# A change to a kernel

A Trainium2 kernel in raw Bass. Each change is traced through the code before it is run; then its result is given, and at the end why.

## The inputs

The reference program's inputs, by name, type and shape:

~~~text
x: float32 [6250, 128]
src: int32 [100000]
dst: int32 [100000]
edge_attr_32: float32 [100000, 32]
L0_gnn_l0_W0: float32 [128, 128]
L0_gnn_l0_b0: float32 [128]
L0_gnn_l0_W1: float32 [128, 128]
L0_gnn_l0_b1: float32 [128]
L0_gnn_l0_mbn_g: float32 [128]
L0_gnn_l0_mbn_b: float32 [128]
L0_gnn_l0_bn_g: float32 [128]
L0_gnn_l0_bn_b: float32 [128]
L0_gnn_l1_W0: float32 [128, 128]
L0_gnn_l1_b0: float32 [128]
L0_gnn_l1_W1: float32 [128, 128]
L0_gnn_l1_b1: float32 [128]
L0_gnn_l1_mbn_g: float32 [128]
L0_gnn_l1_mbn_b: float32 [128]
L0_gnn_l1_bn_g: float32 [128]
L0_gnn_l1_bn_b: float32 [128]
L1_gnn_W_self: float32 [4, 128, 128]
L1_gnn_W_neigh: float32 [4, 128, 128]
L1_gnn_bias: float32 [4, 128]
L2_gnn_W_message: float32 [128, 160]
L2_gnn_W_node: float32 [128, 128]
L2_gnn_W1: float32 [128, 256]
L2_gnn_b1: float32 [128]
L2_gnn_ln1_g: float32 [128]
L2_gnn_ln1_b: float32 [128]
L2_gnn_W2: float32 [128, 128]
L2_gnn_b2: float32 [128]
L2_gnn_ln2_g: float32 [128]
L2_gnn_ln2_b: float32 [128]
L2_gnn_ln_g: float32 [128]
L2_gnn_ln_b: float32 [128]
L3_gnn_W1: float32 [128, 128]
L3_gnn_b1: float32 [128]
L3_gnn_W2: float32 [128, 128]
L3_gnn_b2: float32 [128]
~~~

## The kernel

This version passes the check below. Parts that the changes do not touch are left out, as marked.

~~~python
from contextlib import ExitStack
import concourse.bass as bass
from concourse import mybir
F32 = mybir.dt.float32
F16 = mybir.dt.float16
BF16 = mybir.dt.bfloat16
I32 = mybir.dt.int32
ALU = mybir.AluOpType
ACT = mybir.ActivationFunctionType
AX = mybir.AxisListType.X
P = 128
D = 128
N = 6250
E = 100000
DE = 32
EPS = 1e-5
SRC_W = 128
NS = -(-N // SRC_W)
US = 7
NP = NS * SRC_W
STRIP = US * SRC_W
NU = NP // STRIP
HALF = STRIP // 2
assert NP == NU * STRIP
COLS = 784
LASTP = E // COLS
LASTC = E - LASTP * COLS
FULLP = 112
FAR = 8000
BIG = float(1 << 20)
WD = 4
NWG = 13
NWIN = NWG * P
NKEY = NS * WD
NBATCH = 8
NBW = 14
NBE = 7
NHALF = 2 * NU
NQUAD = NBATCH * NBW // 4
NSUP = 196
PIECE = NSUP // (2 * NHALF)
ELEFT = 48
EWIN = 128
assert NHALF * NBATCH * NBW * WD == NP and NSUP == 2 * NHALF * PIECE and NSUP * 512 == P * COLS
LN_SCALE = 12
CH = HALF
NCH = NP // CH
LASTCH = N - (NCH - 1) * CH
class Sem:
    def __init__(self, handle):
        self.h = handle
        self.base = 0
    def at(self, value):
        return self.base + value
    def due(self, value):
        return not isinstance(value, int) or self.base + value > 0
def cols(c, w=CH):
    return bass.ds(c * w, w)
def chunk_pairs(eng, body):
    with eng.Fori(0, NCH // 2) as q:
        for b in range(2):
            body(q * 2 + b, b)
class Core:
    def __init__(self, nc, ctx):
        self.nc = nc
        self.ctx = ctx
        self.sems = {}
        self.n = 0
    def sem(self, name):
        if name not in self.sems:
            self.sems[name] = Sem(self.ctx.enter_context(self.nc.semaphore(name)))
        return self.sems[name]
    def next(self):
        self.n += 1
        return self.n
    def advance(self, **totals):
        for name, n in totals.items():
# ... lines 78 to 84 stand in the diff
            g = nc.gpsimd
            g.iota(k.iota[:, :], [[1, 256]], base=0, channel_multiplier=0, allow_small_or_imprecise_dtypes=True)
            for m in (k.id16, k.idb, k.idf):
                g.memset(m[:, :], 0.0).then_inc(fill.h, 1)
# ... lines 89 to 102 stand in the diff
            g.affine_select(out=k.tri[:, :], in_=k.tri[:, :], compare_op=ALU.is_gt, fill=0.0, base=0,
                            pattern=[[-1, P]], channel_multiplier=1)
def find_windows(k, src, dst, small):
    nc = k.nc
    ctx = k.ctx
    with ExitStack() as own:
        def sb(name, shape, dt):
            return own.enter_context(nc.sbuf_tensor(name, shape, dt))
        def ps(name, shape, dt):
            return own.enter_context(nc.psum_tensor(name, shape, dt))
        pairs = sb("pairs", [P, COLS, 2], I32)
        first = sb("first", [P, 1], F32)
        starts = sb("starts", [P, NWG], F32)
        ones = sb("ones_w", [P, 1], F32)
        full = sb("full", [P, P], F32)
        firsts = sb("firsts", [P, P], F32)
        junk = sb("junk_w", [P, NWG * P], F32)
        count = sb("count", [P, 2, NWG], F32)
        rowf = sb("rowf", [P, NWG], F32)
        rowi = sb("rowi", [P, NWG], I32)
        rows = sb("rows_w", [P, NWG, COLS], I32)
        off = sb("off", [P, NWG], F32)
        offi = sb("offi", [P, NWG], I32)
        wins = sb("wins", [P, NWG, 2 * P], I32)
        low = sb("low", [P, NWG, P], I32)
        high = sb("high", [P, NWG, P], I32)
        dl = sb("dl", [P, NWG, P], F32)
        away = sb("away", [P, NWG, P], F32)
        lowf = sb("lowf", [P, NWG, P], F32)
        loc = sb("loc", [P, 3, NWG, P], BF16)
        seen = sb("seen", [P, 2], F32)
        verdict = sb("verdict", [P, 4], F32)
        n_spill = sb("n_spill", [1, 1], I32)
        edge = sb("edge", [P, COLS], I32)
        zeros = sb("zeros_w", [P, 2 * P], I32)
        chunk = sb("chunk", [NSUP // 2, 2, P, 4], I32)
        chunk0 = sb("chunk0", [NSUP // 2, 2], F32)
        cdl = sb("cdl", [NSUP // 2, 2, P * 4], F32)
        caway = sb("caway", [NSUP // 2, 2 * P * 4], F32)
        cloc = sb("cloc", [NSUP // 2, 2, 4, P], BF16)
        fb = ps("fb", [P, 512], F32)
        tot = ps("tot", [P, 512], F32)
        turned = [ps(f"turned{i}", [P, 1024], BF16) for i in range(4)]
        e_in, e_pads, e_out = k.sem("e_in"), k.sem("e_pads"), k.sem("e_out")
        iotas, chain, row_in = k.sem("iotas"), k.sem("w_chain"), k.sem("w_rows")
        firsts_T, rows_ok, offs_ok = k.sem("firsts_T"), k.sem("rows_ok"), k.sem("offs_ok")
        win_in, loc_ok, loc_T, loc_out = k.sem("win_in"), k.sem("loc_ok"), k.sem("loc_T"), k.sem("loc_out")
        row_got = [k.sem(f"row_got{b}") for b in range(4)]
        chunk_in, n_out, seen_ok, summed = k.sem("chunk_in"), k.sem("n_out"), k.sem("seen_ok"), k.sem("seen_sum")
        pair_ok, edge_ok, spill_out = k.sem("pair_ok"), k.sem("edge_ok"), k.sem("spill_out")
        si = sb("si", [P, COLS], I32)
        di = sb("di", [P, COLS], I32)
        table = k.edge_pairs.rearrange("(p c) t -> p (c t)", c=COLS)
        flat = k.edge_pairs.rearrange("(a b) t -> a (b t)", b=P)
        with nc.Block() as block:
            @block.sync
            def _(sp):
                sp.wait_ge(e_pads.h, e_pads.at(2))
                for a, t in ((dst, di), (src, si)):
                    for p0, p1 in ((0, FULLP), (FULLP, LASTP)):
                        sp.dma_start(t[p0:p1, :], a[p0 * COLS:p1 * COLS].rearrange("(p c) -> p c", c=COLS)
                                     ).then_inc(e_in.h, 16)
                    sp.dma_start(t[LASTP:P, 0:LASTC], a[LASTP * COLS:E].rearrange("(p c) -> p c", p=1)
                                 ).then_inc(e_in.h, 16)
                sp.wait_ge(e_in.h, e_in.at(96))
                sp.dma_start(k.spill_dst, di[:, :]).then_inc(e_out.h, 16)
                sp.wait_ge(pair_ok.h, pair_ok.at(2))
                sp.dma_start(table, pairs[:, :, :].rearrange("p c t -> p (c t)")).then_inc(e_out.h, 16)
                sp.wait_ge(e_out.h, e_out.at(32))
                sp.sem_inc(row_in.h, 1)
                sp.dma_start(chunk[:, :, :, :].rearrange("q g p i -> q g (p i)"),
                             k.spill_dst.rearrange("p c -> (p c)").rearrange("(g q e) -> q g e", g=2, e=512)
                             ).then_inc(chunk_in.h, 16)
                sp.dma_start(k.spill_src, si[:, :]).then_inc(spill_out.h, 16)
                sp.wait_ge(edge_ok.h, edge_ok.at(1))
                sp.dma_start(k.spill_edge, edge[:, :]).then_inc(spill_out.h, 16)
                for to, a, loaded in small:
                    sp.dma_start(to, a).then_inc(loaded.h, 16)
                sp.wait_ge(n_out.h, n_out.at(1))
                sp.dma_start(k.spill_n, n_spill[:, :]).then_inc(spill_out.h, 16)
                sp.wait_ge(spill_out.h, spill_out.at(48))
            @block.gpsimd
            def _(pool):
                g = nc.gpsimd
                g.iota(starts[:, :], [[WD * P, NWG]], base=0, channel_multiplier=WD,
                       allow_small_or_imprecise_dtypes=True).then_inc(iotas.h, 1)
                g.iota(chunk0[:, :], [[32 * (NSUP // 2), 2]], base=-ELEFT, channel_multiplier=32,
                       allow_small_or_imprecise_dtypes=True).then_inc(iotas.h, 1)
                g.memset(full[:, :], 1.0).then_inc(iotas.h, 1)
                g.iota(edge[:, :], [[1, COLS]], base=0, channel_multiplier=COLS).then_inc(edge_ok.h, 1)
# ... lines 193 to 196 left out
                for i in range(NWG):
                    g.indirect_dma_start(out=rows[:, i, :], out_offset=None, in_=k.spill_dst,
# ... lines 199 to 206 left out
            def _(dve):
# ... lines 208 to 232 left out
                for g in range(2):
                    ins = V.tensor_scalar(cdl[:, g, :], chunk[:, g, :, :].rearrange("q p i -> q (p i)"),
                                          chunk0[:, g:g + 1], None, ALU.subtract)
# ... lines 236 to 244 left out
                for i in range(NWG):
                    if i % 4 == 0:
                        dve.wait_ge(row_got[i // 4].h, row_got[i // 4].at(16 * min(4, NWG - i)))
                    link(V.scalar_tensor_tensor(junk[:, 0:COLS], rows[:, i, :], starts[:, i:i + 1],
# ... lines 249 to 258 left out
                link(V.tensor_tensor(dl[:, :, :], both[:, :, :, 1],
                                     starts[:, :].unsqueeze(2).to_broadcast([P, NWG, P]), ALU.subtract))
# ... lines 261 to 271 left out
                link(V.tensor_scalar(verdict[:, 0:2], tot[:, 0:2], float(E), None, ALU.not_equal))
# ... lines 273 to 301 left out
            def _(act):
                A = nc.scalar
                act.wait_ge(loc_T.h, loc_T.at(1))
                for g in range(2):
                    for i in range(4):
                        ins = A.activation(
                            k.edge_loc[:, g * (NSUP // 2):(g + 1) * (NSUP // 2), i, :],
                            turned[0][:, (4 * g + i) * P:(4 * g + i) * P + NSUP // 2].unsqueeze(2
                                ).to_broadcast([P, NSUP // 2, 2]), ACT.Copy)
                ins.then_inc(loc_out.h, 1)
                for n, to in enumerate((k.win_block, k.win_key, k.win_low)):
                    for piece, w in ((0, 8), (1, NWG - 8)):
                        act.wait_ge(loc_T.h, loc_T.at(2 + 2 * n + piece))
                        A.activation(to[:, piece * 8 * P:(piece * 8 + w) * P, :],
                                     turned[(1 + 2 * n + piece) % 4][:, 0:w * P].unsqueeze(2
                                         ).to_broadcast([P, w * P, 2]), ACT.Copy).then_inc(loc_out.h, 1)
def build_tables(k, ea):
    nc = k.nc
    NEA = 3 * DE + 1
    with ExitStack() as own:
        def sb(name, shape, dt):
            return own.enter_context(nc.sbuf_tensor(name, shape, dt))
        def ps(name, shape, dt):
            return own.enter_context(nc.psum_tensor(name, shape, dt))
        S = sb("S", [P, 2, NBW, SRC_W], BF16)
# ... lines 327 to 340 left out
        hots, batch_used, filled, moved = k.sem("hots"), k.sem("batch_used"), k.sem("filled"), k.sem("moved_q")
# ... lines 342 to 353 left out
        with nc.Block() as block:
            @block.sync
            def _(sp):
# ... lines 357 to 374 left out
                for h in range(NHALF):
# ... lines 376 to 380 left out
                    sp.wait_ge(moved.h, moved.at((h + 1) * NQUAD))
# ... lines 382 to 396 left out
            def _(pool):
# ... lines 398 to 400 left out
                def piece(h, b, first, more=0):
# ... lines 402 to 416 left out
                    g.tensor_tensor(r, f, hi, ALU.subtract).then_inc(chain.h, 1)
# ... lines 418 to 422 left out
                    g.tensor_tensor(lo, r, mid, ALU.subtract).then_inc(split.h, 1)
# ... lines 424 to 431 left out
            def _(dve):
                V = nc.vector
                V.memset(zeros[:, :], 0.0).then_inc(set_.h, 1)
                def hot(to, iota, at, n, w):
                    return V.tensor_tensor(
                        to.rearrange("p n (c t) -> p n c t", t=2),
                        iota.rearrange("p (c t) -> p c t", t=2).unsqueeze(1).to_broadcast([P, n, w // 2, 2]),
                        at.unsqueeze(2).to_broadcast([P, n, w // 2, 2]), ALU.is_equal)
                def body(s, b, first):
                    h = s * 2 + b
                    for j in range(NBATCH):
# ... lines 443 to 449 left out
                        V.tensor_tensor(Bk[:, q, :, :],
                                        k.iota[:, 0:NS].unsqueeze(1).to_broadcast([P, NBW, NS]),
                                        k.win_block[:, at, 0:1].to_broadcast([P, NBW, NS]),
                                        ALU.is_equal)
# ... lines 454 to 462 left out
            def _(act):
                A = nc.scalar
                def read_ea(h, b, s, n=HALF):
# ... lines 466 to 468 left out
                    A.activation(sums[:, b, 0:n], eab[b][0:NEA, 0:n], ACT.Copy).then_inc(ea_read.h, 1)
                def body(s, b, first):
# ... lines 471 to 473 left out
                    for q in range(NQUAD):
                        act.wait_ge(filled.h, filled.at(h * NQUAD + q + 1))
                        A.activation(
                            stage[:, b, :, q * 4 * WD:(q + 1) * 4 * WD].rearrange("p b (w d) -> p w b d", d=WD),
                            pair[q % 2][:, :].rearrange("p (t c) -> p t c", t=2)[:, :, 0:2 * NKEY].rearrange(
                                "p t (w b d) -> p t w b d", w=2, d=WD), ACT.Copy).then_inc(moved.h, 1)
# ... lines 480 to 486 left out
            def _(pe):
# ... lines 488 to 490 left out
                def body(s, b, first):
# ... lines 492 to 495 left out
                    for j in range(NBATCH):
# ... lines 497 to 499 left out
                        for i in range(NBW):
                            w = j * NBW + i
                            quad = w // 4
                            if w % 4 == 0 and not (first and b == 0 and quad < 2):
                                pe.wait_ge(moved.h, moved.at(h * NQUAD + quad - 1))
# ... lines 505 to 534 left out
def find_factors(k):
# ... lines 536 to 538 left out
    rows = [k.factors[i].rearrange("(p c) -> p c", c=P) for i in range(3)]
    with nc.Block() as block:
        @block.sync
        def _(sp):
# ... lines 543 to 545 left out
            for i in range(3):
                sp.wait_ge(deg_step.h, deg_step.at(4 + i))
                sp.dma_start(rows[i], deg[:, i, :]).then_inc(fac_out.h, 16)
            sp.wait_ge(fac_out.h, fac_out.at(48))
        @block.gpsimd
        def _(pool):
            pool.wait_ge(deg_in.h, deg_in.at(32))
            nc.gpsimd.affine_select(out=deg[:, 0, :], in_=deg[:, 0, :], compare_op=ALU.is_ge, fill=1.0, base=N - 1,
                                    pattern=[[-1, P]], channel_multiplier=-P).then_inc(deg_step.h, 1)
# ... lines 555 to 570 left out
    k.advance(deg_in=32, deg_step=6, deg_root=1, fac_out=48)
def small_loads(k, w):
# ... lines 573 to 576 left out
    turned = [("msg", w["L2_gnn_W_message"][:, 0:D]), ("node", w["L2_gnn_W_node"]),
              ("up_h", w["L2_gnn_W1"][:, 0:D]), ("up_m", w["L2_gnn_W1"][:, D:2 * D]), ("down", w["L2_gnn_W2"])]
# ... lines 579 to 591 left out
    loads += [(k.raw_e[:, i * DE:(i + 1) * DE], w["L2_gnn_W_message"][:, D:D + DE], w_in) for i in range(3)]
    loads += [(k.W[name], a, w_in) for name, a in straight]
    k.w_in = 16 * len(loads)
    loads += [(k.rows[i:i + 1, :], a.rearrange("(a f) -> a f", a=1), v_in) for i, a in enumerate(vectors)]
    return loads
X_PART = (NS - 1) // 4
def start_x(k, x):
# ... lines 599 to 601 left out
    rowsn = k.B[:, :].rearrange("p (b f) -> p b f", f=D)
    with nc.Block() as block:
        @block.vector
        def _(dve):
            nc.vector.memset(k.B[:, full * D:NP], 0.0).then_inc(x_pad.h, 1)
# ... lines 607 to 614 left out
def turn_x(k):
    nc = k.nc
    x_T, x_copied, x_in = k.sem("x_T"), k.sem("x_copied"), [k.sem(f"x_in{i}") for i in range(4)]
    rowsn = k.B[:, :].rearrange("p (b f) -> p b f", f=D)
    NGRP = -(-NS // 4)
    with nc.Block() as block:
        @block.tensor
        def _(pe):
            for g in range(NGRP):
                if 4 * g % X_PART == 0 and 4 * g < NS - 1:
                    part = 4 * g // X_PART
                    pe.wait_ge(x_in[part].h, x_in[part].at(32 if part == 3 else 16))
                if g >= 4:
                    pe.wait_ge(x_copied.h, x_copied.at(g - 3))
                for i in range(4 * g, min(4 * g + 4, NS)):
                    mm = nc.tensor.transpose(k.bank[4 + g % 4][:, (i % 4) * P:(i % 4 + 1) * P], rowsn[:, i, :],
                                             k.idf[:, :])
                mm.then_inc(x_T.h, 1)
        @block.vector
        def _(dve):
            for g in range(NGRP):
                dve.wait_ge(x_T.h, x_T.at(g + 1))
                n = min(4, NS - 4 * g) * P
                nc.vector.tensor_copy(k.A[:, g * 512:g * 512 + n], k.bank[4 + g % 4][:, 0:n]).then_inc(x_copied.h, 1)
def turn_weights(k):
    nc = k.nc
    w_in, v_in, w_T, w_out = k.sem("w_in"), k.sem("v_in"), k.sem("w_T"), k.sem("w_out")
    nv, nt = k.nv, len(k.turned)
    jobs = [(k.bank[i % 4][:, 0:D], k.raw[:, i, :], k.idf[:, :], k.W[name]) for i, name in enumerate(k.turned)]
    jobs.append((k.bank[nt % 4][0:3 * DE, 0:D], k.raw_e[:, :], k.idf[:, :], k.W["msg_e"]))
    jobs.append((k.bank[(nt + 1) % 4][:, 0:nv], k.rows[:, :], k.idf[0:nv, 0:nv], k.vectors[:, 0:nv]))
    with nc.Block() as block:
        @block.tensor
        def _(pe):
            pe.wait_ge(w_in.h, w_in.at(k.w_in))
            pe.wait_ge(v_in.h, v_in.at(16 * nv))
            for i, (turned, raw, identity, _) in enumerate(jobs):
                if i >= 4:
                    pe.wait_ge(w_out.h, w_out.at(i - 3))
                nc.tensor.transpose(turned, raw, identity).then_inc(w_T.h, 1)
        @block.scalar
        def _(act):
            for i, (turned, _, _, to) in enumerate(jobs):
                act.wait_ge(w_T.h, w_T.at(i + 1))
                nc.scalar.activation(to, turned, ACT.Copy).then_inc(w_out.h, 1)
def residual(k, y):
    nc = k.nc
    with nc.Block() as block:
        @block.vector
        def _(dve):
            with dve.Fori(0, NU) as s:
                at = cols(s, STRIP)
                nc.vector.tensor_tensor(k.A[:, at], k.A[:, at], y[:, at], ALU.add)
def store_out(k, out):
    nc = k.nc
    o_T, o_copied, o_out = k.sem("o_T"), k.sem("o_copied"), k.sem("o_out")
    full = NS - 1
    rowsn = k.B[:, :].rearrange("p (b f) -> p b f", f=D)
    NGRP = -(-NS // 4)
    with nc.Block() as block:
        @block.tensor
        def _(pe):
            for g in range(NGRP):
                if o_copied.due(g - 3):
                    pe.wait_ge(o_copied.h, o_copied.at(g - 3))
                for i in range(4 * g, min(4 * g + 4, NS)):
                    mm = nc.tensor.transpose(k.bank[g % 4][:, (i % 4) * P:(i % 4 + 1) * P],
                                             k.A[:, i * P:(i + 1) * P], k.idf[:, :])
                mm.then_inc(o_T.h, 1)
        @block.scalar
        def _(act):
            for g in range(NGRP):
                act.wait_ge(o_T.h, o_T.at(g + 1))
                n = min(4, NS - 4 * g) * P
                nc.scalar.activation(k.B[:, g * 512:g * 512 + n], k.bank[g % 4][:, 0:n], ACT.Copy
                                     ).then_inc(o_copied.h, 1)
        @block.sync
        def _(sp):
            for g in range(NGRP - 1):
                sp.wait_ge(o_copied.h, o_copied.at(g + 1))
                sp.dma_start(out[g * 512:(g + 1) * 512, :].rearrange("(b p) f -> p b f", p=P),
                             rowsn[:, 4 * g:4 * g + 4, :]).then_inc(o_out.h, 16)
            sp.wait_ge(o_copied.h, o_copied.at(NGRP))
            sp.dma_start(out[full * P:N, :], rowsn[0:N - full * P, full, :]).then_inc(o_out.h, 16)
            sp.wait_ge(o_out.h, o_out.at(16 * NGRP))
def layer_norm(k, src, dst, squares, gain=None, shift=None, add=False):
# ... lines 701 to 706 stand in the diff
        def _(pe):
            def means(c, b):
                pe.wait_ge(centred.h, centred.at(c + 1))
                if add:
                    pe.wait_ge(added.h, added.at(c + 1))
                    pe.sem_inc(turn.h, 1)
                nc.tensor.matmul(k.bank[b][:, 0:CH], k.avg[:, :], src[:, cols(c)], start=True, stop=True
                                 ).then_inc(mean.h, 1)
            chunk_pairs(pe, means)
            for c in range(NCH):
# ... lines 717 to 727 stand in the diff
            V = nc.vector
            dve.sem_inc(centred.h, 2)
            def centre(c, b):
                dve.wait_ge(mean.h, mean.at(c + 1))
                V.tensor_tensor(dst[:, cols(c)], src[:, cols(c)], k.bank[b][:, 0:CH], ALU.subtract
                                ).then_inc(centred.h, 1)
            def scale(c, b):
                dve.wait_ge(spread.h, spread.at(c + 1))
                at = cols(c)
                if gain is None:
                    V.scalar_tensor_tensor(dst[:, at], dst[:, at], 0.0, k.bank[3 + b][:, 0:CH], ALU.max, ALU.mult
                                           ).then_inc(final.h, 1)
                else:
                    V.scalar_tensor_tensor(dst[:, at], dst[:, at], gain, k.bank[3 + b][:, 0:CH], ALU.mult, ALU.mult
                                           ).then_inc(final.h, 1)
            def residual(c, b):
                V.tensor_tensor(src[:, cols(c)], src[:, cols(c)], dst[:, cols(c)], ALU.add).then_inc(added.h, 1)
            if add:
                chunk_pairs(dve, residual)
                dve.wait_ge(added.h, added.at(NCH))
# ... lines 748 to 753 stand in the diff
            A = nc.scalar
            def square(c, b):
                act.wait_ge(centred.h, centred.at(2 + c + 1))
                A.activation(squares[:, cols(c)], dst[:, cols(c)], ACT.Square).then_inc(squared.h, 1)
            def shift_in(c, b):
                act.wait_ge(final.h, final.at(c + 1))
                A.activation(dst[:, cols(c)], dst[:, cols(c)], ACT.Identity, bias=shift)
            chunk_pairs(act, square)
# ... lines 762 to 770 stand in the diff
    summed, moved, row_in = k.sem("p_summed"), k.sem("p_moved"), k.sem("row_in")
    with nc.Block() as block:
        @block.tensor
        def _(pe):
            def body(c, b):
                pe.wait_ge(moved.h, moved.at(c + 1))
                nc.tensor.matmul(k.bank[b][:, 0:CH], weight, v[:, cols(c)], start=True, stop=True
                                 ).then_inc(summed.h, 1)
            chunk_pairs(pe, body)
        @block.vector
        def _(dve):
            dve.sem_inc(moved.h, 2)
            dve.wait_ge(row_in.h, row_in.at(0))
            def body(c, b):
                dve.wait_ge(summed.h, summed.at(c + 1))
                nc.vector.tensor_tensor(v[:, cols(c)], k.bank[b][:, 0:CH], factor[:, cols(c)], ALU.mult
                                        ).then_inc(moved.h, 1)
            chunk_pairs(dve, body)
    k.advance(p_summed=NCH, p_moved=NCH + 2)
def product(k, terms, dst, func, bias, stats=False):
    nc = k.nc
    summed, moved = k.sem("summed"), k.sem("moved")
    with nc.Block() as block:
        @block.tensor
        def _(pe):
            def body(c, b):
                pe.wait_ge(moved.h, moved.at(c + 1))
                for i, (w, v) in enumerate(terms):
                    mm = nc.tensor.matmul(k.bank[b][:, 0:CH], w, v[:, cols(c)], start=(i == 0),
                                          stop=(i == len(terms) - 1))
                mm.then_inc(summed.h, 1)
            chunk_pairs(pe, body)
        @block.scalar
        def _(act):
            act.sem_inc(moved.h, 2)
            def body(c, b):
                act.wait_ge(summed.h, summed.at(c + 1))
                nc.scalar.activation(dst[:, cols(c)], k.bank[b][:, 0:CH], func, bias=bias).then_inc(moved.h, 1)
            chunk_pairs(act, body)
        @block.vector
        def _(dve):
            if stats:
                for c in range(NCH):
                    n = CH if c < NCH - 1 else LASTCH
                    dve.wait_ge(moved.h, moved.at(2 + c + 1))
                    nc.vector.bn_stats(k.bn_stats[:, c, :], dst[:, c * CH:c * CH + n])
    k.advance(summed=NCH, moved=NCH + 2)
def batch_norm_relu(k, v, gain, shift):
    nc = k.nc
    stat, bn_root, bn_scaled = k.sem("bn_stat"), k.sem("bn_root"), k.sem("bn_scaled")
    st, mv = k.bn_stats, k.bn_mv
    with nc.Block() as block:
        @block.vector
        def _(dve):
            V = nc.vector
            V.bn_aggr(mv[:, 0:2], st[:, :, :].rearrange("p a b -> p (a b)")).then_inc(stat.h, 1)
            dve.wait_ge(bn_root.h, bn_root.at(1))
            V.reciprocal(mv[:, 3:4], mv[:, 2:3]).then_inc(stat.h, 1)
            dve.wait_ge(stat.h, stat.at(2))
            V.tensor_tensor(mv[:, 4:5], mv[:, 3:4], gain, ALU.mult).then_inc(stat.h, 1)
            dve.wait_ge(stat.h, stat.at(3))
            with dve.Fori(0, NU) as s:
                at = cols(s, STRIP)
                V.tensor_scalar(v[:, at], v[:, at], mv[:, 0:1], mv[:, 4:5], ALU.subtract, ALU.mult
                                ).then_inc(bn_scaled.h, 1)
        @block.scalar
        def _(act):
            act.wait_ge(stat.h, stat.at(1))
            nc.scalar.activation(mv[:, 2:3], mv[:, 1:2], ACT.Sqrt, bias=k.eps[:, 0:1]).then_inc(bn_root.h, 1)
            with act.Fori(0, NU) as s:
                act.wait_ge(bn_scaled.h, bn_scaled.at(s + 1))
                at = cols(s, STRIP)
                nc.scalar.activation(v[:, at], v[:, at], ACT.Relu, bias=shift)
    k.advance(bn_stat=3, bn_root=1, bn_scaled=NU)
NBUF = 7
PIECES = [(t, lo, hi) for t in range(NU) for lo, hi in ((0, 4), (4, US))]
NSG = -(-NS // 4)
def load_piece(k, sp, tbuf, s, i):
    t, lo, hi = PIECES[i]
    sp.dma_start(tbuf[:, i % NBUF, 0:hi - lo, :],
# ... lines 851 to 857 left out
def split_and_pool(k, v, over_src, scaled, dst, factor, own=None, signed=False, load_factor=True,
                   peaks=False, layer=None):
    with k.nc.sbuf_tensor(f"tbuf{k.next()}", [P, NBUF, 4, STRIP], F16) as tbuf:
# ... lines 861 to 865 left out
def split_rows(k, v, over_src, signed, scaled, tbuf=None, tops_of=None, keep=False):
# ... lines 867 to 874 left out
    with nc.Block() as block:
# ... lines 876 to 886 left out
        def _(dve):
# ... lines 888 to 914 left out
            for g in range(ng):
                w = min(4, nb - 4 * g)
                dve.wait_ge(hi_ok.h, hi_ok.at(g + 1))
                V.scalar_tensor_tensor(k.hs[:, 4 * g:4 * g + w, 1, :],
                                       k.bank[g % 4][:, 0:w * P].rearrange("p (a f) -> p a f", f=P), unit,
                                       k.hs[:, 4 * g:4 * g + w, 0, :], ALU.mult, ALU.subtract
# ... lines 921 to 923 left out
        def _(act):
            if scaled is not None:
                act.wait_ge(top.h, top.at(tops))
                with act.Fori(0, NU) as s:
                    at = cols(s, STRIP)
                    nc.scalar.activation(scaled[:, at], v[:, at], ACT.Copy, scale=m[:, 2:3]).then_inc(scaled_ok.h, 1)
            for g in range(ng):
                w = min(4, nb - 4 * g)
                act.wait_ge(turned.h, turned.at(g + 1))
                nc.scalar.activation(k.hs[:, 4 * g:4 * g + w, 0, :],
                                     k.bank[g % 4][:, 0:w * P].rearrange("p (a f) -> p a f", f=P), ACT.Copy,
# ... lines 935 to 948 left out
    k.advance(top=tops, scaled=NU if scaled is not None else 0, turned=ng, hi_ok=ng, lo_ok=ng)
def pool_neighbours(k, dst, factor, own, tbuf, load_factor, v, layer):
# ... lines 951 to 955 left out
    summed, moved, v_kept = k.sem("layer_summed"), k.sem("layer_moved"), k.sem("v_kept")
# ... lines 957 to 959 left out
    with nc.Block() as block:
# ... lines 961 to 972 left out
        def _(pe):
            def transform(s):
                for h in range(2):
                    pe.wait_ge(moved.h, moved.at(2 * s + h + 1))
# ... lines 977 to 1012 left out
        def _(act):
# ... lines 1014 to 1016 left out
            if layer is not None:
                act.sem_inc(moved.h, 2)
                act.wait_ge(v_kept.h, v_kept.at(16))
                def replace(c, b):
                    act.wait_ge(summed.h, summed.at(c + 1))
                    nc.scalar.activation(v[:, cols(c)], k.bank[2 + b][:, 0:CH], layer[2], bias=layer[3]
                                         ).then_inc(moved.h, 1)
                chunk_pairs(act, replace)
        @block.vector
        def _(dve):
# ... lines 1027 to 1029 left out
            def note_peaks(s):
                for h in range(2):
                    dve.wait_ge(moved.h, moved.at(2 * s + h + 3))
# ... lines 1033 to 1057 left out
    for b in range(NBUF):
        a_in[b].base += 16 * NU * NH // NBUF
    k.advance(table_used=NU * NH + NBUF, acc_full=NU, acc_read=2 * NU + 2)
    if load_factor:
        k.advance(fac_in=16)
    if layer is not None:
        k.advance(layer_summed=NCH, layer_moved=NCH + 2, v_kept=16)
def pool_sources(k, dst, tbuf):
# ... lines 1066 to 1112 left out
    for s in range(NU):
        a_in[s].base += 16 * NSG
    k.advance(turned_used=NSG * NU, src_read=NSG + 2)
def overflow(k, table, gather_at, scatter_at, width, values=None, dst=None, factor=False,
# ... lines 1117 to 1119 left out
    sums = k.spill_sums if width == D else k.spill_sums_e
# ... lines 1121 to 1123 left out
    with ExitStack() as ctx:
        def sb(name, shape, dt):
            return ctx.enter_context(nc.sbuf_tensor(f"{name}{i}", shape, dt))
# ... lines 1127 to 1133 left out
        rows = sb("rows_g", [P, width], F32)
# ... lines 1135 to 1137 left out
        same = sb("same", [P, P], F32)
# ... lines 1139 to 1141 left out
        bank = k.bank
# ... lines 1143 to 1149 left out
        with nc.Block() as block:
# ... lines 1151 to 1177 left out
            def _(pool):
                n = pool.value_load(k.spill_n[0:1, 0:1], min_val=0, max_val=E)
                with pool.If(n > 0):
# ... lines 1181 to 1187 left out
                    with pool.Fori(0, COLS) as c:
                        pool.wait_ge(o_dve.h, o_dve.at(c * NV + 1))
                        pool.sem_inc(k.sem("turn_o").h, 1)
                        g.indirect_dma_start(out=rows[:, 0:tw], out_offset=None, in_=table,
# ... lines 1192 to 1205 left out
            def _(dve):
                n = dve.value_load(k.spill_n[0:1, 0:1], min_val=0, max_val=E)
                with dve.If(n > 0):
                    V = nc.vector
                    chain, step = k.sem("o_chain"), [0]
                    V.memset(rows[:, 0:tw], 0.0)
                    if dst is None:
                        V.memset(rows[:, tw:width], 1.0)
                        V.memset(k.A[:, :], 0.0)
# ... lines 1215 to 1223 left out
                    with dve.Fori(0, COLS) as c:
# ... lines 1225 to 1232 left out
                        V.tensor_scalar(same[:, :], bank[2][:, 0:P], scolf[:, 0:1], None, ALU.is_equal
# ... lines 1234 to 1243 left out
                    for b in range(NS):
                        dve.wait_ge(o_T.h, o_T.at(NKEEP + b + 1))
                        at = slice(b * P, (b + 1) * P)
                        t = bank[b % 2][0:width, 0:P]
                        if dst is None:
                            V.tensor_copy(k.A[0:width, at], t).then_inc(o_add.h, 1)
# ... lines 1250 to 1257 left out
                    for c in range(NCH if layer is not None else 0):
                        at = slice(c * CH, (c + 1) * CH)
                        dve.wait_ge(o_summed.h, o_summed.at(c + 1))
                        if layer[2] is ACT.Relu:
                            V.tensor_scalar(values[:, at], bank[4 + c % 2][:, 0:CH], layer[3], 0.0, ALU.add, ALU.max
                                            ).then_inc(o_moved.h, 1)
                        else:
                            V.tensor_scalar(values[:, at], bank[4 + c % 2][:, 0:CH], layer[3], None, ALU.add
# ... lines 1266 to 1269 left out
            def _(pe):
                n = pe.value_load(k.spill_n[0:1, 0:1], min_val=0, max_val=E)
                with pe.If(n > 0):
# ... lines 1273 to 1279 left out
                    with pe.Fori(0, COLS) as c:
# ... lines 1281 to 1284 left out
                        T.matmul(bank[3][:, 0:width], same[:, :], rows[:, :], start=True, stop=True
# ... lines 1286 to 1294 left out
                    for c in range(NCH if layer is not None else 0):
                        at = slice(c * CH, (c + 1) * CH)
                        if c >= 2:
                            pe.wait_ge(o_moved.h, o_moved.at(c - 1))
                        T.matmul(bank[4 + c % 2][:, 0:CH], layer[0], values[:, at], start=True, stop=False)
                        T.matmul(bank[4 + c % 2][:, 0:CH], layer[1], dst[:, at], start=False, stop=True
                                 ).then_inc(o_summed.h, 1)
    k.sem("turn_o")
    k.advance(o_load=16 if kept is not None else 0, o_summed=NCH if layer is not None else 0,
              o_moved=NCH if layer is not None else 0, o_in=32, o_zero=NZERO, o_dve=NV * COLS, o_pe=2 * COLS,
# ... lines 1305 to 1307 left out
def elu_stage(k, sums, factor, bias, dst):
# ... lines 1309 to 1316 left out
                V.tensor_tensor(sums[:, at], sums[:, at], factor[:, at], ALU.mult).then_inc(scaled.h, 1)
            with dve.Fori(0, NU) as s:
                at = cols(s, STRIP)
                dve.wait_ge(scaled.h, scaled.at(s + 1))
                V.tensor_scalar(dst[:, at], sums[:, at], bias, 0.0, ALU.add, ALU.min).then_inc(low.h, 1)
            with dve.Fori(0, NU) as s:
                at = cols(s, STRIP)
                dve.wait_ge(exped.h, exped.at(s + 1))
                V.scalar_tensor_tensor(dst[:, at], dst[:, at], -1.0, sums[:, at], ALU.add, ALU.add)
        @block.scalar
        def _(act):
            with act.Fori(0, NU) as s:
                at = cols(s, STRIP)
                act.wait_ge(low.h, low.at(s + 1))
                nc.scalar.activation(sums[:, at], sums[:, at], ACT.Relu, bias=bias)
                nc.scalar.activation(dst[:, at], dst[:, at], ACT.Exp).then_inc(exped.h, 1)
    k.advance(elu_scaled=NU, elu_low=NU, elu_exp=NU)
def load_factor_row(k, row):
    with k.nc.Block() as block:
        @block.sync
        def _(sp):
            sp.dma_start(k.C[:, :], k.factors[row:row + 1, :].to_broadcast([P, NP])).then_inc(k.sem("row_in").h, 16)
    k.advance(row_in=16)
def load_ea(k, into, wait=False):
    nc = k.nc
    got = k.sem("easum_in")
    with nc.Block() as block:
        @block.sync
        def _(sp):
            if wait:
                sp.wait_ge(got.h, got.at(16))
            else:
                sp.dma_start(into[0:3 * DE, :], k.ea_sums[0:3 * DE, ELEFT:ELEFT + NP]).then_inc(got.h, 16)
def store_start(k, kept, v):
    with k.nc.Block() as block:
        @block.sync
        def _(sp):
            sp.dma_start(kept, v).then_inc(k.sem("kept").h, 16)
    k.advance(kept=16)
def wait_kept(k):
    kept = k.sem("kept")
    with k.nc.Block() as block:
        @block.sync
        def _(sp):
            sp.wait_ge(kept.h, kept.at(0))
def start_sources(k, tbuf):
    nc = k.nc
    with nc.Block() as block:
        @block.sync
        def _(sp):
            for s in range(NU):
                load_turned(k, sp, tbuf, 0, s)
            sp.dma_start(k.hs[:, :, :, :], k.hs_kept).then_inc(k.sem("hs_in").h, 16)
        @block.scalar
        def _(act):
            act.dma_start(k.C[:, :], k.factors[0:1, :].to_broadcast([P, NP])).then_inc(k.sem("c_in").h, 16)
def wait_sources(k):
    hs_in, c_in = k.sem("hs_in"), k.sem("c_in")
    with k.nc.Block() as block:
        @block.sync
        def _(sp):
            sp.wait_ge(hs_in.h, hs_in.at(16))
            sp.wait_ge(c_in.h, c_in.at(16))
            sp.dma_start(k.A[:, :], k.x_kept).then_inc(k.sem("back").h, 16)
def wait_back(k):
    back = k.sem("back")
    with k.nc.Block() as block:
        @block.sync
        def _(sp):
            sp.wait_ge(back.h, back.at(16))
def program(nc, w, out):
    with ExitStack() as ctx:
        k = Core(nc, ctx)
        def sb(name, shape, dt):
            return ctx.enter_context(nc.sbuf_tensor(name, shape, dt))
        k.iota = sb("iota", [P, 256], BF16)
        k.id16 = sb("id16", [P, P], F16)
        k.idb = sb("idb", [P, P], BF16)
        k.idf = sb("idf", [P, P], F32)
        k.tri = sb("tri", [P, P], F32)
# ... lines 1397 to 1403 stand in the diff
        k.table = nc.dram_tensor("table", [NU, P, NS, STRIP], F16).ap()
        k.ea_sums = nc.dram_tensor("ea_sums", [3 * DE + 1, NP + 2 * ELEFT], F32).ap()
        k.edge_pairs = nc.dram_tensor("edge_pairs", [P * COLS, 2], I32).ap()
        k.spill_src = nc.dram_tensor("spill_src", [P, COLS], I32).ap()
        k.spill_dst = nc.dram_tensor("spill_dst", [P, COLS], I32).ap()
        k.spill_edge = nc.dram_tensor("spill_edge", [P, COLS], I32).ap()
        k.spill_n = nc.dram_tensor("spill_n", [1, 1], I32).ap()
        k.spill_rows = nc.dram_tensor("spill_rows", [NP, D], F32).ap()
        k.spill_sums = nc.dram_tensor("spill_sums", [NP, D], F32).ap()
        k.spill_sums_e = nc.dram_tensor("spill_sums_e", [NP, DE + 1], F32).ap()
        k.x_kept = nc.dram_tensor("x_kept", [P, NP], F32).ap()
        k.h_kept = nc.dram_tensor("h_kept", [P, NP], F32).ap()
        k.hs_kept = nc.dram_tensor("hs_kept", [P, NS, 2, P], F16).ap()
        constants(k)
        k.weights = sb("weights", [P, 20, D], F32)
        k.vectors = sb("vectors", [P, 32], F32)
        k.raw = sb("raw", [P, 5, D], F32)
        k.raw_e = sb("raw_e", [P, 3 * DE], F32)
        k.rows = sb("rows", [26, D], F32)
        k.span = sb("span", [P, 4], F32)
        k.rstd = sb("rstd", [NCH, CH], F32)
        with ExitStack() as early:
            k.A, k.B, k.H = (early.enter_context(nc.sbuf_tensor(f"{n}_early", [P, NP], F32)) for n in "ABH")
            k.hs = early.enter_context(nc.sbuf_tensor("hs_early", [P, NS, 2, P], F16))
            k.bank = [early.enter_context(nc.psum_tensor(f"early{i}", [P, 512], F32)) for i in range(8)]
            start_x(k, w["x"])
            turn_x(k)
            store_start(k, k.x_kept, k.A[:, :])
            layer_norm(k, k.A, k.H, k.B)
            store_start(k, k.h_kept, k.H[:, :])
            split_rows(k, k.H, False, False, None)
            store_start(k, k.hs_kept, k.hs[:, :, :, :])
            wait_kept(k)
        with ExitStack() as lists:
            k.win_low, k.win_key, k.win_block = (lists.enter_context(nc.sbuf_tensor(f"win_{n}", [P, NWIN, 2], BF16))
                                                 for n in ("low", "key", "block"))
            k.edge_loc = lists.enter_context(nc.sbuf_tensor("edge_loc", [P, NSUP, 4, 2], BF16))
            find_windows(k, w["src"], w["dst"], small_loads(k, w))
            build_tables(k, w["edge_attr_32"])
        k.hs = sb("hs", [P, NS, 2, P], F16)
        k.bn_stats = sb("bn_stats", [P, NCH, 6], F32)
        k.bn_mv = sb("bn_mv", [P, 8], F32)
        k.peaks = sb("peaks", [P, NCH], F32)
        k.deg = sb("deg_rows", [NS, 3, P], F32)
        k.A, k.B, k.C, k.H = (sb(n, [P, NP], F32) for n in "ABCH")
        k.bank = [ctx.enter_context(nc.psum_tensor(f"acc{i}", [P, 512], F32)) for i in range(8)]
        A, B, C, H, W, vec = k.A, k.B, k.C, k.H, k.W, k.vec
        overflow(k, w["edge_attr_32"], k.spill_edge, k.spill_dst, DE + 1,
                 rebuild=((k.ea_sums[0:DE, ELEFT:ELEFT + NP], A[0:DE, :]),
                          (k.ea_sums[DE:3 * DE, ELEFT:ELEFT + NP], A[2 * DE:4 * DE, :]),
                          (k.ea_sums[3 * DE:3 * DE + 1, ELEFT:ELEFT + NP], A[DE:DE + 1, :])))
        overflow(k, w["edge_attr_32"], k.spill_edge, k.spill_src, DE + 1,
                 rebuild=((k.degrees.rearrange("(a c) -> a c", a=1), A[DE:DE + 1, :]),))
        find_factors(k)
        for l in range(2):
            v0 = 6 * l
            if l:
                split_and_pool(k, H, False, B, B, 0, load_factor=False)
            else:
                with nc.sbuf_tensor("tbuf0", [P, NBUF, 4, STRIP], F16) as tbuf:
                    start_sources(k, tbuf)
                    turn_weights(k)
                    wait_sources(k)
                    pool_sources(k, B, tbuf)
            overflow(k, k.spill_rows, k.spill_dst, k.spill_src, D, H, B, True, kept=None if l else k.h_kept)
            product(k, [(W["ab"[l] + "0"], B)], B, ACT.Identity, vec(v0), stats=True)
            batch_norm_relu(k, B, vec(v0 + 1), vec(v0 + 2))
            product(k, [(W["ab"[l] + "1"], B)], H, ACT.Identity, vec(v0 + 3), stats=True)
            batch_norm_relu(k, H, vec(v0 + 4), vec(v0 + 5))
        wait_back(k)
        layer_norm(k, A, H, B, add=True)
        for l in range(4):
            layer = (W[f"self{l}"], W[f"neigh{l}"], ACT.Relu if l < 3 else ACT.Identity, vec(12 + l))
            split_and_pool(k, H, True, B if l else None, B, 1, load_factor=(l == 0), peaks=True, layer=layer)
            overflow(k, k.spill_rows, k.spill_src, k.spill_dst, D, H, B, True, kept=k.h_kept, layer=layer)
        layer_norm(k, A, H, B, add=True)
        load_ea(k, C)
        split_and_pool(k, H, True, None, B, None)
        overflow(k, k.spill_rows, k.spill_src, k.spill_dst, D, H, B)
        load_ea(k, C, wait=True)
# ... lines 1484 to 1491 left out
        layer_norm(k, A, H, B, add=True)
        for l in range(2):
            product_times(k, W[f"g{l}"], H, C)
            split_and_pool(k, H, True, B, B, None, own=H, signed=True)
            overflow(k, k.spill_rows, k.spill_src, k.spill_dst, D, H, B)
# ... lines 1497 to 1508 left out
def kernel(**inputs):
# ... lines 1510 to 1519 left out
    out = nc.dram_tensor("out_0_dram", (N, D), _mybir.dt.float32, kind="ExternalOutput").ap()
# ... lines 1521 to 1523 left out
~~~

## The check

Each version is built for the chip and then run in the instruction-level simulator with its race detector on. The run must end, and the outputs must be finite and agree with the reference within bounds. A version can fail by a data race, a semaphore race, a deadlock, NaN or inf, wrong values, a read of memory that it has not written, or a refusal by the build. The simulator fills memory that was never written with NaN and refuses most reads of bytes that still belong to an earlier tile.

## Change 1, to the kernel above

~~~diff
--- before.py
+++ after.py
@@ -78,7 +78,7 @@
             self.sems[name].base += n
 def constants(k):
     nc = k.nc
-    fill = k.sem("fill")
+    fill, ones_set = k.sem("fill"), k.sem("ones_set")
     with nc.Block() as block:
         @block.gpsimd
         def _(pool):
@@ -89,14 +89,19 @@
             g.memset(k.tri[:, :], 1.0).then_inc(fill.h, 1)
             g.memset(k.avg[:, :], 1.0 / D)
             g.memset(k.gather[:, :, :], 1.0 / D).then_inc(fill.h, 1)
-            g.memset(k.spread[:, :, :], 1.0).then_inc(fill.h, 1)
+            g.memset(k.spread[:, :, :], 0.0).then_inc(fill.h, 1)
+            g.memset(k.parts[:, :], 0.0)
             g.memset(k.eps[:, :], EPS)
             g.memset(k.zero[:, :], 0.0)
             pool.wait_ge(fill.h, fill.at(6))
             g.affine_select(out=k.gather[:, :, :], in_=k.gather[:, :, :], compare_op=ALU.is_equal, fill=0.0, base=0,
                             pattern=[[-1, NCH], [1, NCH]], channel_multiplier=0)
-            g.affine_select(out=k.spread[:, :, :], in_=k.spread[:, :, :], compare_op=ALU.is_equal, fill=0.0, base=0,
-                            pattern=[[-1, NCH], [0, D]], channel_multiplier=1)
+            for i in range(3):
+                if i:
+                    pool.wait_ge(ones_set.h, ones_set.at(i))
+                g.affine_select(out=k.spread[:, :, :], in_=k.spread[:, :, :], compare_op=ALU.not_equal, fill=1.0,
+                                base=-32 * i, pattern=[[-1, NCH], [0, D]], channel_multiplier=1
+                                ).then_inc(ones_set.h, 1)
             for m in (k.id16, k.idb, k.idf):
                 g.affine_select(out=m[:, :], in_=m[:, :], compare_op=ALU.not_equal, fill=1.0, base=0,
                                 pattern=[[-1, P]], channel_multiplier=1)
@@ -701,6 +706,7 @@
     nc = k.nc
     mean, centred, squared = k.sem("ln_mean"), k.sem("ln_centred"), k.sem("ln_squared")
     var, rooted, inverse = k.sem("ln_var"), k.sem("ln_rooted"), k.sem("ln_inverse")
+    middle, moved = k.sem("ln_middle"), k.sem("ln_moved")
     spread, final, added, turn = k.sem("ln_spread"), k.sem("ln_final"), k.sem("ln_added"), k.sem("ln_turn")
     with nc.Block() as block:
         @block.tensor
@@ -717,11 +723,12 @@
                 pe.wait_ge(squared.h, squared.at(c + 1))
                 nc.tensor.matmul(k.bank[2][0:NCH, 0:CH], k.gather[:, c, :], squares[:, c * CH:(c + 1) * CH],
                                  start=(c == 0), stop=(c == NCH - 1)).then_inc(var.h, 1)
-            pe.wait_ge(inverse.h, inverse.at(1))
+            pe.wait_ge(inverse.h, inverse.at(4))
+            pe.wait_ge(moved.h, moved.at(1))
             for c in range(NCH):
                 if c >= 2:
                     pe.wait_ge(final.h, final.at(c - 1))
-                nc.tensor.matmul(k.bank[3 + c % 2][:, 0:CH], k.spread[:, c, :], k.rstd[:, :], start=True, stop=True
+                nc.tensor.matmul(k.bank[3 + c % 2][:, 0:CH], k.spread[:, c, :], k.parts[:, :], start=True, stop=True
                                  ).then_inc(spread.h, 1)
         @block.vector
         def _(dve):
@@ -748,6 +755,12 @@
             chunk_pairs(dve, centre)
             dve.wait_ge(rooted.h, rooted.at(1))
             V.reciprocal(k.rstd[:, :], k.rstd[:, :]).then_inc(inverse.h, 1)
+            dve.wait_ge(inverse.h, inverse.at(1))
+            V.tensor_copy(k.parts[0:NCH, :], k.rstd[:, :]).then_inc(inverse.h, 1)
+            dve.wait_ge(inverse.h, inverse.at(2))
+            V.tensor_tensor(k.rstd[:, :], k.rstd[:, :], k.parts[0:NCH, :], ALU.subtract).then_inc(inverse.h, 1)
+            dve.wait_ge(middle.h, middle.at(1))
+            V.tensor_tensor(k.parts[64:64 + NCH, :], k.rstd[:, :], k.middle[:, :], ALU.subtract).then_inc(inverse.h, 1)
             chunk_pairs(dve, scale)
         @block.scalar
         def _(act):
@@ -762,9 +775,13 @@
             act.wait_ge(var.h, var.at(NCH))
             A.activation(k.rstd[:, :], k.bank[2][0:NCH, 0:CH], ACT.Sqrt, bias=k.eps[0:NCH, 0:1]
                          ).then_inc(rooted.h, 1)
+            act.wait_ge(inverse.h, inverse.at(3))
+            A.activation(k.middle[:, :], k.rstd[:, :], ACT.Copy).then_inc(middle.h, 1)
+            act.wait_ge(middle.h, middle.at(1))
+            A.activation(k.parts[32:32 + NCH, :], k.middle[:, :], ACT.Copy).then_inc(moved.h, 1)
             if shift is not None:
                 chunk_pairs(act, shift_in)
-    k.advance(ln_mean=NCH, ln_centred=NCH + 2, ln_squared=NCH, ln_var=NCH, ln_rooted=1, ln_inverse=1,
+    k.advance(ln_mean=NCH, ln_centred=NCH + 2, ln_squared=NCH, ln_var=NCH, ln_rooted=1, ln_inverse=4, ln_middle=1, ln_moved=1,
               ln_spread=NCH, ln_final=NCH, ln_added=NCH if add else 0)
 def product_times(k, weight, v, factor):
     nc = k.nc
@@ -1397,7 +1414,9 @@
         k.avg = sb("avg", [P, P], F32)
         k.eps = sb("eps", [P, 1], F32)
         k.gather = sb("gather", [P, NCH, NCH], F32)
-        k.spread = sb("spread", [NCH, NCH, D], F32)
+        k.spread = sb("spread", [3 * 32, NCH, D], BF16)
+        k.parts = sb("parts", [3 * 32, CH], BF16)
+        k.middle = sb("middle", [NCH, CH], BF16)
         k.zero = sb("zero", [P, 1], F32)
         k.factors = nc.dram_tensor("factors", [3, NP], F32).ap()
         k.degrees = nc.dram_tensor("degrees", [NP], F32).ap()
~~~

### Trace

1. The diff, hunk by hunk.
- Hunk 1: new semaphore `ones_set`.
- Hunk 2: `k.spread` is set to 0.0 instead of 1.0; new `g.memset(k.parts[:, :], 0.0)`; one `affine_select` on `k.spread` becomes three in-place ones with `base=-32 * i`, chained on `ones_set`.
- Hunk 3: new semaphores `ln_middle`, `ln_moved`.
- Hunk 4: PE waits for `inverse.at(4)` and `moved.at(1)`; the broadcast matmul into `k.bank[3 + c % 2]` reads `k.parts` instead of `k.rstd`.
- Hunk 5: DVE gains a copy into `k.parts[0:NCH]`, an in-place subtract on `k.rstd`, and a subtract into `k.parts[64:64 + NCH]`.
- Hunk 6: ACT gains copies `k.rstd` to `k.middle` and `k.middle` to `k.parts[32:32 + NCH]`; `advance` gets `ln_inverse=4, ln_middle=1, ln_moved=1`.
- Hunk 7: `spread` becomes [96, NCH, D] bf16; new `parts` [96, CH] and `middle` [NCH, CH], both bf16.

2. Constants. NS = 49, NP = 6272, STRIP = 896, NU = 7, CH = 448, NCH = 14. The three row groups of `parts` are partitions 0–13, 32–45 and 64–77, all below 96.

3. Does `fill` still reach 6 after the `spread` memset? Increments: three identities, `tri`, `gather`, `spread`, which gives 6. `pool.wait_ge(fill.h, fill.at(6))` needs all of them, so the memset of `k.spread` is complete before select 0. The `parts` memset carries no increment.

4. The three selects. The index expression is `-32*i + p - c` for partition p and chunk c. The identity selects with `not_equal, fill=1.0` on zeros show the meaning: the input is kept where the expression is nonzero and 1.0 is filled where it is zero. Select 0 puts ones at p = c, select 1 at p = 32 + c, select 2 at p = 64 + c (c = 13 gives 13, 45, 77). Each reads what the previous one wrote. Select 1 waits `ones_set.at(1)`, select 2 waits `ones_set.at(2)`; at each wait only one increment can have supplied the value, since the next select is not yet issued. The count ends at 3 and nothing waits on it again. Select 2 is first read by a PE matmul in a later block.

5. Is the `k.parts` memset ordered before its users? Nothing in `constants` touches `parts` again. Its next accesses are in `layer_norm`, several `nc.Block()` blocks later. The printed code relies on block ends for such hand-overs: `residual` and `turn_x` end on writes that no later block waits for by semaphore, and `k.eps` is handed to ACT this way. What a block end does is not printed, and the Trainium skill does not say; if it did not order engines, `k.A` from `turn_x` would already race in the version that passes. Rows 14–31, 46–63 and 78–95 therefore hold 0.0, and the matmul reads no unwritten bytes.

6. The DVE and ACT chain, first call, all bases 0.
- ACT Sqrt writes `rstd`, `rooted` = 1. DVE waits for it; the reciprocal makes `inverse` 1.
- `dve.wait_ge(inverse.h, inverse.at(1))`, then the copy writes hi into `parts[0:14]`, `inverse` = 2.
- Wait at 2, then `rstd = rstd - hi`, `inverse` = 3. The Trainium skill, "VectorE: DVE Perf Modes", warns that a same-engine read after write needs a semaphore; both links have one.
- `act.wait_ge(inverse.h, inverse.at(3))`, ACT reads `rstd`, writes `middle`, `middle` semaphore = 1.
- DVE waits `middle.at(1)`, reads `rstd` and `middle`, writes `parts[64:78]`, `inverse` = 4.
- ACT waits `middle.at(1)`, writes `parts[32:46]`, `moved` = 1.

Does the last DVE subtract read `rstd` without a wait on 3? Its wait on `middle` follows the ACT copy, which followed `inverse.at(3)`, so the in-place subtract is complete. The final DVE and ACT instructions overlap, but both only read `middle` and write different partitions of `parts`.

7. Semaphore ambiguity. ACT's wait for 3 cannot be met by the fourth increment, which depends on ACT's own `middle`. PE's wait for 4 needs all four. `middle` and `moved` get one increment per call. The new names `ln_middle` and `ln_moved` match no printed semaphore name; both are created before `k.advance` indexes them.

8. Deadlock? PE: means, variance, then waits `inverse` 4 and `moved` 1. DVE reaches those increments without needing `spread`. ACT's new lines come before `shift_in`, which waits on `final`; `final` depends on `spread`, which depends on `moved`, already issued. Later trips are unchanged: c = 0, 1 use banks 3, 4; c = 2 waits `final.at(1)`; c = 13 waits `final.at(12)`. No cycle forms.

9. Second call. Bases: `inverse` 4, `middle` 1, `moved` 1, equal to the totals of step 6. Can the new write of `parts[0:14]` overtake the earlier call's PE reads? DVE's earlier `scale(13)` waited `spread.at(14)`, the completion of all 14 matmuls. ACT's write of `parts[32:46]` follows the new `inverse.at(3)`, which comes after that on DVE. The rewrite of `middle` is behind the same wait.

10. Operand legality. The matmul has lhsT `k.spread[:, c, :]` [96, 128] bf16 and rhs `k.parts` [96, 448] bf16, both starting at partition 0, with fp32 output of 448 columns inside one bank and `start=True`. The Trainium skill, "VectorE: DVE Perf Modes", says the back end refuses a `tensor_tensor` whose SBUF inputs start on different partitions. Both new subtracts have inputs starting at 0 (`rstd` with `parts[0:14]`, `rstd` with `middle`), which is the purpose of `middle`. Only outputs are shifted, to starts 64 and 32, with 14 partitions inside one quadrant. Whether an ACT output may start in another quadrant than its input, the Trainium skill does not say. This is left as the open risk and is not closed here.

11. Values. Column j of chunk c gets `parts[c] + parts[32 + c] + parts[64 + c]` = hi + mid + lo. Three bf16 terms carry about 24 bits, the weights 1.0 and 0.0 are exact, and accumulation is fp32. `rstd` is finite because of `eps`. No printed line reads `rstd` after the last DVE subtract until the next Sqrt rewrites it.

12. Space per partition. `spread` falls from 14·128·4 = 7168 to 3584 bytes; `parts` and `middle` add 896 each. Net change: −1792 bytes.

13. Weighing. No race, ambiguous wait, cycle or unwritten read follows from the printed lines. The riskiest new access is the PE read of `k.parts`, written by three engines; it is closed by `inverse.at(4)`, `moved.at(1)` and the block boundaries after the memset. The risk left is a refusal of the partition-shifted outputs or of the mixed fp32 and bf16 inputs. The version should pass.

Verdict before the run: it passes the check (chance of passing: 82 in 100).

### Result

The version passed the check. It also gave the right result on a Trainium2 chip.

## Why change 1 passed

A near version failed with a data race:

~~~text
RaceCondition: Serialization hazard (Pool instruction with Q7 core 2 reading SBUF partitions 32-47 then Pool instruction with Q7 core 0 reading SBUF partitions 32-47): the earlier instruction is Pool instruction #17 and engine Pool is only synchronized with Pool instructions through #13 when the current instruction issues; two Q7 cores both reading, or both writing, the same 16 SBUF partitions at the same time can corrupt data and hang the Pool engine (seen on trn2 hardware). Make the Pool engine wait for the earlier instruction's completion before it issues the current one.
Earlier instruction:
[cut]
~~~

From that version to this one:

~~~diff
--- before.py
+++ after.py
@@ -79,5 +79,5 @@
 def constants(k):
     nc = k.nc
-    fill = k.sem("fill")
+    fill, ones_set = k.sem("fill"), k.sem("ones_set")
     with nc.Block() as block:
         @block.gpsimd
@@ -90,5 +90,5 @@
             g.memset(k.avg[:, :], 1.0 / D)
             g.memset(k.gather[:, :, :], 1.0 / D).then_inc(fill.h, 1)
-            g.memset(k.spread[:, :, :], 1.0).then_inc(fill.h, 1)
+            g.memset(k.spread[:, :, :], 0.0).then_inc(fill.h, 1)
             g.memset(k.parts[:, :], 0.0)
             g.memset(k.eps[:, :], EPS)
@@ -98,7 +98,9 @@
                             pattern=[[-1, NCH], [1, NCH]], channel_multiplier=0)
             for i in range(3):
-                rows = slice(32 * i, 32 * i + 32)
-                g.affine_select(out=k.spread[rows, :, :], in_=k.spread[rows, :, :], compare_op=ALU.is_equal, fill=0.0,
-                                base=0, pattern=[[-1, NCH], [0, D]], channel_multiplier=1)
+                if i:
+                    pool.wait_ge(ones_set.h, ones_set.at(i))
+                g.affine_select(out=k.spread[:, :, :], in_=k.spread[:, :, :], compare_op=ALU.not_equal, fill=1.0,
+                                base=-32 * i, pattern=[[-1, NCH], [0, D]], channel_multiplier=1
+                                ).then_inc(ones_set.h, 1)
             for m in (k.id16, k.idb, k.idf):
                 g.affine_select(out=m[:, :], in_=m[:, :], compare_op=ALU.not_equal, fill=1.0, base=0,
~~~

The weakest place was the build of `k.spread`, which now needs ones on three diagonals over 96 partitions.

The near version ran three selects on `slice(32 * i, 32 * i + 32)` with no wait between them. The slices are disjoint, but the Q7 cores of a Pool instruction are counted from the operand's start partition. The select on partitions 32–63 therefore reads 32–47 with core 0. The message names an earlier Pool instruction, #17, reading 32–47 with core 2, which means an operand starting at partition 0; that is the select on `k.gather`, all 128 partitions, issued after `pool.wait_ge(fill.h, fill.at(6))`. The numbering agrees: with #13 as the `k.spread` memset, the last to increment `fill`, the memsets of `k.parts`, `k.eps` and `k.zero` are #14 to #16 and the `k.gather` select is #17. The deciding rule comes from the message: two cores reading the same 16 partitions at once can corrupt data and hang Pool.

This version selects on `k.spread[:, :, :]`, start 0, so each core keeps its own 16 partitions, as in the neighbouring selects on `k.gather` and the identities; that alignment also protects the unwaited `k.gather` select. The three selects now rewrite the same bytes, and `pool.wait_ge(ones_set.h, ones_set.at(i))` orders them. The full-height form without that wait: not run.

In `layer_norm`, `inverse.at(4)` and `moved.at(1)` cover all three writes into `k.parts` before the matmul.

The trace in hindsight. Steps 4 and 7 held: the chain on `ones_set`, and the waits before PE reads `k.parts`. Step 4 never checked the neighbouring Pool instructions for two cores on one partition group; operands starting at partition 0 close that, and the near version failed there. Step 5 rested on unprinted block-end behaviour and on the passing code. Steps 10 and 13 left the partition-shifted outputs and the mixed fp32 and bf16 inputs open; the build accepted them, and the chip run gave the right result.

To carry over. When Pool compute instructions are added or sliced by partition, work out which Q7 core serves each 16 partitions, counting from the operand's start, and compare with earlier Pool instructions not yet waited for. Disjoint slices or different tensors do not rule out two cores on the same partitions.
